# Reordering the second-layer score matmuls and retuning when TensorE resumes the weight-folding matmuls in the prologue

A Trainium2 kernel in raw Bass, reviewed for correctness before it was run.

## The reference

~~~python
import numpy as np
import jax
import jax.numpy as jnp
def _softmax(x, axis=-1):
    return jax.nn.softmax(x, axis=axis)
def _gelu(x):
    return jax.nn.gelu(x, approximate=True)
def _silu(x):
    return jax.nn.silu(x)
def _sigmoid(x):
    return jax.nn.sigmoid(x)
def _layernorm(x, axis=-1, eps=1e-05):
    m = jnp.mean(x, axis=axis, keepdims=True)
    v = jnp.var(x, axis=axis, keepdims=True)
    return (x - m) / jnp.sqrt(v + eps)
def _scatter_add(tgt, idx, src, axis=0):
    return tgt.at[idx].add(src)
def _segment_sum(src, seg, n):
    return jax.ops.segment_sum(src, seg, n)
kernel_name = 'mk_dlrm_tower_d1_rec_r8_939ece'
def setup_inputs(seed: int=0):
    np.random.seed(seed)
    _w = jnp.asarray
    def _rec_inputs():
        import jax
        import jax.numpy as jnp
        _tk = jax.random.key(seed)
        dense_ctx = jax.random.normal(jax.random.fold_in(_tk, 190), (512, 16), jnp.float32)
        ids = jnp.stack([jax.random.randint(jax.random.fold_in(_tk, 200 + f), (512,), 0, v, jnp.int32) for f, v in enumerate([1000, 125000, 12500, 125000, 1250, 125000, 12500, 1250, 125000, 1000, 125000, 12500, 1000, 125000, 1250, 1000, 125000, 12500, 1000, 12500, 1000, 1000, 1250, 1000, 1000, 1000])], axis=1)
        tbl_0 = 0.05 * jax.random.normal(jax.random.fold_in(_tk, 500 + 0), (1000, 32), jnp.float32)
        tbl_1 = 0.05 * jax.random.normal(jax.random.fold_in(_tk, 500 + 1), (125000, 32), jnp.float32)
        tbl_2 = 0.05 * jax.random.normal(jax.random.fold_in(_tk, 500 + 2), (12500, 32), jnp.float32)
        tbl_3 = 0.05 * jax.random.normal(jax.random.fold_in(_tk, 500 + 3), (125000, 32), jnp.float32)
        tbl_4 = 0.05 * jax.random.normal(jax.random.fold_in(_tk, 500 + 4), (1250, 32), jnp.float32)
        tbl_5 = 0.05 * jax.random.normal(jax.random.fold_in(_tk, 500 + 5), (125000, 32), jnp.float32)
        tbl_6 = 0.05 * jax.random.normal(jax.random.fold_in(_tk, 500 + 6), (12500, 32), jnp.float32)
        tbl_7 = 0.05 * jax.random.normal(jax.random.fold_in(_tk, 500 + 7), (1250, 32), jnp.float32)
        tbl_8 = 0.05 * jax.random.normal(jax.random.fold_in(_tk, 500 + 8), (125000, 32), jnp.float32)
        tbl_9 = 0.05 * jax.random.normal(jax.random.fold_in(_tk, 500 + 9), (1000, 32), jnp.float32)
        tbl_10 = 0.05 * jax.random.normal(jax.random.fold_in(_tk, 500 + 10), (125000, 32), jnp.float32)
        tbl_11 = 0.05 * jax.random.normal(jax.random.fold_in(_tk, 500 + 11), (12500, 32), jnp.float32)
        tbl_12 = 0.05 * jax.random.normal(jax.random.fold_in(_tk, 500 + 12), (1000, 32), jnp.float32)
        tbl_13 = 0.05 * jax.random.normal(jax.random.fold_in(_tk, 500 + 13), (125000, 32), jnp.float32)
        tbl_14 = 0.05 * jax.random.normal(jax.random.fold_in(_tk, 500 + 14), (1250, 32), jnp.float32)
        tbl_15 = 0.05 * jax.random.normal(jax.random.fold_in(_tk, 500 + 15), (1000, 32), jnp.float32)
        tbl_16 = 0.05 * jax.random.normal(jax.random.fold_in(_tk, 500 + 16), (125000, 32), jnp.float32)
        tbl_17 = 0.05 * jax.random.normal(jax.random.fold_in(_tk, 500 + 17), (12500, 32), jnp.float32)
        tbl_18 = 0.05 * jax.random.normal(jax.random.fold_in(_tk, 500 + 18), (1000, 32), jnp.float32)
        tbl_19 = 0.05 * jax.random.normal(jax.random.fold_in(_tk, 500 + 19), (12500, 32), jnp.float32)
        tbl_20 = 0.05 * jax.random.normal(jax.random.fold_in(_tk, 500 + 20), (1000, 32), jnp.float32)
        tbl_21 = 0.05 * jax.random.normal(jax.random.fold_in(_tk, 500 + 21), (1000, 32), jnp.float32)
        tbl_22 = 0.05 * jax.random.normal(jax.random.fold_in(_tk, 500 + 22), (1250, 32), jnp.float32)
        tbl_23 = 0.05 * jax.random.normal(jax.random.fold_in(_tk, 500 + 23), (1000, 32), jnp.float32)
        tbl_24 = 0.05 * jax.random.normal(jax.random.fold_in(_tk, 500 + 24), (1000, 32), jnp.float32)
        tbl_25 = 0.05 * jax.random.normal(jax.random.fold_in(_tk, 500 + 25), (1000, 32), jnp.float32)
        _rk = jax.random.fold_in(_tk, 7)
        W_top1 = 0.0606339 * jax.random.normal(jax.random.fold_in(_tk, 801), (272, 512), jnp.float32)
        W_top2 = 0.0441942 * jax.random.normal(jax.random.fold_in(_tk, 802), (512, 256), jnp.float32)
        W_top3 = 0.0625 * jax.random.normal(jax.random.fold_in(_tk, 803), (256, 1), jnp.float32)
        b_top1 = jnp.zeros((512,), jnp.float32)
        b_top2 = jnp.zeros((256,), jnp.float32)
        return (dense_ctx, ids, tbl_0, tbl_1, tbl_2, tbl_3, tbl_4, tbl_5, tbl_6, tbl_7, tbl_8, tbl_9, tbl_10, tbl_11, tbl_12, tbl_13, tbl_14, tbl_15, tbl_16, tbl_17, tbl_18, tbl_19, tbl_20, tbl_21, tbl_22, tbl_23, tbl_24, tbl_25, W_top1, b_top1, W_top2, b_top2, W_top3)
    dense_ctx, ids, tbl_0, tbl_1, tbl_2, tbl_3, tbl_4, tbl_5, tbl_6, tbl_7, tbl_8, tbl_9, tbl_10, tbl_11, tbl_12, tbl_13, tbl_14, tbl_15, tbl_16, tbl_17, tbl_18, tbl_19, tbl_20, tbl_21, tbl_22, tbl_23, tbl_24, tbl_25, W_top1, b_top1, W_top2, b_top2, W_top3 = _rec_inputs()
    def _L0_rec_setup():
        import jax, jax.numpy as jnp
        import numpy as np
        M_FIELDS = 26
        H1 = 128
        H2 = 128
        BATCH = 256
        EMB_K = 32
        def _cin_layer(x_prev, x0, W, b):
            return jnp.einsum('bik,bjk,hij->bhk', x_prev, x0, W) + b[None, :, None]
        key = jax.random.key(seed)
        k0, k1, k2, k3, k4 = jax.random.split(key, 5)
        inputs = jax.random.normal(k0, (BATCH, M_FIELDS, EMB_K), dtype=jnp.float32)
        W1 = jax.random.normal(k1, (H1, M_FIELDS, M_FIELDS), dtype=jnp.float32) * 0.05
        b1 = jax.random.normal(k2, (H1,), dtype=jnp.float32) * 0.05
        W2 = jax.random.normal(k3, (H2, H1, M_FIELDS), dtype=jnp.float32) * 0.05
        b2 = jax.random.normal(k4, (H2,), dtype=jnp.float32) * 0.05
        return {'inputs': inputs, 'W1': W1, 'b1': b1, 'W2': W2, 'b2': b2}
    _L0_rec_all = _L0_rec_setup()
    _L0_rec_in = {k: v for k, v in _L0_rec_all.items() if k in ('W1', 'b1', 'W2', 'b2')}
    del _L0_rec_all
    return {'dense_ctx': dense_ctx, 'ids': ids, 'tbl_0': tbl_0, 'tbl_1': tbl_1, 'tbl_2': tbl_2, 'tbl_3': tbl_3, 'tbl_4': tbl_4, 'tbl_5': tbl_5, 'tbl_6': tbl_6, 'tbl_7': tbl_7, 'tbl_8': tbl_8, 'tbl_9': tbl_9, 'tbl_10': tbl_10, 'tbl_11': tbl_11, 'tbl_12': tbl_12, 'tbl_13': tbl_13, 'tbl_14': tbl_14, 'tbl_15': tbl_15, 'tbl_16': tbl_16, 'tbl_17': tbl_17, 'tbl_18': tbl_18, 'tbl_19': tbl_19, 'tbl_20': tbl_20, 'tbl_21': tbl_21, 'tbl_22': tbl_22, 'tbl_23': tbl_23, 'tbl_24': tbl_24, 'tbl_25': tbl_25, 'W_top1': W_top1, 'b_top1': b_top1, 'W_top2': W_top2, 'b_top2': b_top2, 'W_top3': W_top3, 'L0_rec_W1': _L0_rec_in['W1'], 'L0_rec_b1': _L0_rec_in['b1'], 'L0_rec_W2': _L0_rec_in['W2'], 'L0_rec_b2': _L0_rec_in['b2']}
def reference(dense_ctx, ids, tbl_0, tbl_1, tbl_2, tbl_3, tbl_4, tbl_5, tbl_6, tbl_7, tbl_8, tbl_9, tbl_10, tbl_11, tbl_12, tbl_13, tbl_14, tbl_15, tbl_16, tbl_17, tbl_18, tbl_19, tbl_20, tbl_21, tbl_22, tbl_23, tbl_24, tbl_25, W_top1, b_top1, W_top2, b_top2, W_top3, L0_rec_W1, L0_rec_b1, L0_rec_W2, L0_rec_b2):
    import jax
    import jax.numpy as jnp
    def _L0_rec_ref(inputs, W1, b1, W2, b2):
        import jax, jax.numpy as jnp
        import numpy as np
        M_FIELDS = 26
        H1 = 128
        H2 = 128
        BATCH = 256
        EMB_K = 32
        def _cin_layer(x_prev, x0, W, b):
            return jnp.einsum('bik,bjk,hij->bhk', x_prev, x0, W) + b[None, :, None]
        x1 = _cin_layer(inputs, inputs, W1, b1)
        x2 = _cin_layer(x1, inputs, W2, b2)
        res = jnp.concatenate([x1, x2], axis=1)
        return jnp.sum(res, axis=-1)
    e = jnp.stack([tbl_0[ids[:, 0]], tbl_1[ids[:, 1]], tbl_2[ids[:, 2]], tbl_3[ids[:, 3]], tbl_4[ids[:, 4]], tbl_5[ids[:, 5]], tbl_6[ids[:, 6]], tbl_7[ids[:, 7]], tbl_8[ids[:, 8]], tbl_9[ids[:, 9]], tbl_10[ids[:, 10]], tbl_11[ids[:, 11]], tbl_12[ids[:, 12]], tbl_13[ids[:, 13]], tbl_14[ids[:, 14]], tbl_15[ids[:, 15]], tbl_16[ids[:, 16]], tbl_17[ids[:, 17]], tbl_18[ids[:, 18]], tbl_19[ids[:, 19]], tbl_20[ids[:, 20]], tbl_21[ids[:, 21]], tbl_22[ids[:, 22]], tbl_23[ids[:, 23]], tbl_24[ids[:, 24]], tbl_25[ids[:, 25]]], axis=1)
    z = _L0_rec_ref(e, L0_rec_W1, L0_rec_b1, L0_rec_W2, L0_rec_b2)
    z = z.reshape(z.shape[0], -1)
    h = jnp.concatenate([z, dense_ctx], axis=1)
    h = jnp.maximum(h @ W_top1 + b_top1, 0.0)
    h = jnp.maximum(h @ W_top2 + b_top2, 0.0)
    y = h @ W_top3
    return y
_drawn_inputs = setup_inputs
def setup_inputs(seed=0):
    import zlib
    import numpy as np
    out = dict(_drawn_inputs(seed))
    spreads = {'b_top1': (0.0, 0.8), 'b_top2': (0.0, 0.8)}
    factors = {'tbl_0': 8.0,
     'tbl_1': 8.0,
     'tbl_2': 8.0,
     'tbl_3': 8.0,
     'tbl_4': 8.0,
     'tbl_5': 8.0,
     'tbl_6': 8.0,
     'tbl_7': 8.0,
     'tbl_8': 8.0,
     'tbl_9': 8.0,
     'tbl_10': 8.0,
     'tbl_11': 8.0,
     'tbl_12': 8.0,
     'tbl_13': 8.0,
     'tbl_14': 8.0,
     'tbl_15': 8.0,
     'tbl_16': 8.0,
     'tbl_17': 8.0,
     'tbl_18': 8.0,
     'tbl_19': 8.0,
     'tbl_20': 8.0,
     'tbl_21': 7.69,
     'tbl_22': 8.0,
     'tbl_23': 8.0,
     'tbl_24': 8.0,
     'tbl_25': 8.0,
     'L0_rec_W1': 7.893,
     'L0_rec_W2': 3.924,
     'dense_ctx': 5.185}
    for name, (base, spread) in spreads.items():
        noise = np.random.default_rng([zlib.crc32(name.encode()), seed]).standard_normal(out[name].shape)
        drawn = base * np.exp(spread * noise) if base else spread * noise
        out[name] = jnp.asarray(drawn.astype(out[name].dtype))
    for name, factor in factors.items():
        out[name] = (out[name] * factor).astype(out[name].dtype)
    return out
~~~

## The kernel before

This version passed the check below.

~~~python
import concourse.bass as bass
from concourse import mybir
from concourse.alu_op_type import AluOpType as ALU
from contextlib import ExitStack
FIELDS, K, BATCH, HID = 26, 32, 512, 128
CHUNK = 128
CHUNKS = BATCH // CHUNK
QUADS = 4
GROUPS = CHUNK // QUADS
STARTS, SIZES = (0, 10, 18), (10, 8, 8)
D, E, F = 0, 1, 2
PARTS = (E, F, D)
ND, NE, NF = SIZES
TRI = [n * (n + 1) // 2 for n in SIZES]
ROWS_AT = (0, TRI[0], TRI[0] + TRI[1])
ONE = sum(TRI)
NY = ONE + 1
NEF = NE * NF
NX = NEF + NE + NF
CY = FIELDS + 1
CX = ND + 1
PCOLS = NY + NX
CROSS = NEF + ND * (NE + NF)
MROWS = CROSS // 2
DEEP = ND // 2
RCOLS = NY + CROSS
WRAP = tuple(n // 2 - 1 for n in SIZES)
EMB_AT = (0, ND + WRAP[0], ND + NE + WRAP[0] + WRAP[1])
EMB_COLS = FIELDS + sum(WRAP)
YB, XB = 4, 8
U1, U2 = 512, 256
def shift_row(part, s):
    n = SIZES[part]
    return ROWS_AT[part] + (s * n if s <= n // 2 else (n - s) * n + s)
def tower_kernel(nc, dense_t, ids, tables, w_top1, b_top1, w_top2, b_top2, w_top3, w1, b1, w2t, b2, out):
    f32, i32 = mybir.dt.float32, mybir.dt.int32
    ACT = mybir.ActivationFunctionType
    assert NY == 128 and NEF == 64 and NE == NF and CROSS == NE * (ND + NF) + NF * ND and ND % 2 == 0
    with ExitStack() as ctx:
        def sb(name, shape, dt=f32):
            return ctx.enter_context(nc.sbuf_tensor(name, shape, dt))
        def sem(name):
            return ctx.enter_context(nc.semaphore(name))
        def view(t, offset, dims, at=0, parts=128):
            row = 1
            for n in t.shape[1:]:
                row *= n
            return bass.AP(t, at * row + offset, [[row, parts]] + [list(d) for d in dims])
        ids_all = sb("ids_all", [128, CHUNKS, FIELDS], i32)
        rows = sb("rows", [128, FIELDS, K])
        emb = sb("emb", [128, GROUPS, EMB_COLS])
        blk = sb("blk", [128, GROUPS, QUADS, CY])
        prod = sb("prod", [128, GROUPS, PCOLS])
        t_y = sb("t_y", [NY, CY, CHUNK])
        t_x = sb("t_x", [128, 1 + DEEP, CHUNK])
        t_f = sb("t_f", [128, ND, CHUNK])
        w1_raw = sb("w1_raw", [128, FIELDS, FIELDS])
        wq = sb("wq", [128, FIELDS, FIELDS])
        w2 = sb("w2", [128, FIELDS, HID])
        wq_y = sb("wq_y", [128, NY])
        wq_cross = sb("wq_cross", [128, 3, CROSS])
        r = sb("r", [128, FIELDS, RCOLS])
        s_x = sb("s_x", [128, ND, NEF])
        v_y = sb("v_y", [NY, FIELDS, HID])
        v_x = sb("v_x", [2 * NEF, DEEP, HID])
        u_y = sb("u_y", [NY, HID])
        u_m = sb("u_m", [MROWS, 2, HID])
        m_x = sb("m_x", [MROWS, 2, CHUNK])
        ident = sb("ident", [128, 128])
        b2_col = sb("b2_col", [128, 1])
        kb2 = sb("kb2", [128, 1])
        z = sb("z", [128, 2, CHUNK])
        dense = sb("dense", [16, BATCH])
        wt1 = sb("wt1", [128, 2, U1])
        wt1d = sb("wt1d", [16, U1])
        bt1 = sb("bt1", [128, U1 // 128])
        wt2 = sb("wt2", [128, U1 // 128, U2])
        bt2 = sb("bt2", [128, U2 // 128])
        wt3 = sb("wt3", [128, U2 // 128])
        h1 = sb("h1", [128, U1 // 128, CHUNK])
        h2 = sb("h2", [128, U2 // 128, CHUNK])
        y = sb("y", [1, BATCH])
        bank = [ctx.enter_context(nc.psum_tensor(f"bank{n}", [128, 512], f32)) for n in range(8)]
        ps_y, ps_x = bank[0:2], bank[2:4]
        ps_z = bank[4:6]
        ps_h1 = (bank[6], bank[7], bank[4], bank[5])
        ps_h2, ps_out = (bank[6], bank[7]), bank[4]
        ids_loaded, w1_loaded, w2_loaded, b1_loaded = sem("ids_loaded"), sem("w1_loaded"), sem("w2_loaded"), sem("b1_loaded")
        mlp_loaded, b2_loaded = sem("mlp_loaded"), sem("b2_loaded")
        rows_in = [sem(f"rows_in{p}") for p in range(3)]
        rows_used = [sem(f"rows_used{p}") for p in range(3)]
        presets = sem("presets")
        ident_ready = sem("ident_ready")
        dve_done = sem("dve_done")
        wq_ready = sem("wq_ready")
        cross_mm, cross_out = sem("cross_mm"), sem("cross_out")
        cross_added = sem("cross_added")
        turned, turned_out = sem("turned"), sem("turned_out")
        kb2_ready = sem("kb2_ready")
        pairs_ready = sem("pairs_ready")
        blk_copied = sem("blk_copied")
        prod_ready = sem("prod_ready")
        y_mm, x_mm = sem("y_mm"), sem("x_mm")
        y_out, x_out = sem("y_out"), sem("x_out")
        z2_mm, z1_mm, z2_out, z1_out = sem("z2_mm"), sem("z1_mm"), sem("z2_out"), sem("z1_out")
        m_moved = sem("m_moved")
        h1_mm, h1_out, h2_mm, h2_out = sem("h1_mm"), sem("h1_out"), sem("h2_mm"), sem("h2_out")
        out_mm, out_out, stored = sem("out_mm"), sem("out_out"), sem("stored")
        NYB, NXB = GROUPS // YB, GROUPS // XB
        TURN_U = [("uy", 0, 1), ("um", 0, 2)]
        TURN_V = [("vy", n, min(4, FIELDS - n)) for n in range(0, FIELDS, 4)] + [("vx", n, min(4, DEEP - n)) for n in range(0, DEEP, 4)]
        U1T, U2T = U1 // 128, U2 // 128
        M_LOADS = (1 + ND) * 16
        CROSS_BANKS = 6
        TURN_BANKS = (6, 7) + (5, 4, 6, 7, 0, 1, 2, 3, 4)
        GATED = 5
        block = ctx.enter_context(nc.Block())
        @block.sync
        def _(sp):
            sp.dma_start(ids_all[:, :, :], ids.rearrange("(c p) f -> p c f", p=CHUNK)).then_inc(ids_loaded, 16)
            sp.dma_start(w1_raw[:, :, :], w1).then_inc(w1_loaded, 16)
            half = FIELDS // 2
            sp.dma_start(w2[:, 0:half, :], w2t[:, 0:half, :]).then_inc(w2_loaded, 16)
            sp.dma_start(w2[:, half:, :], w2t[:, half:, :]).then_inc(w2_loaded, 16)
            sp.dma_start(wt1[:, :, :], w_top1[0:2 * HID, :].rearrange("(t p) n -> p t n", p=128)).then_inc(mlp_loaded, 16)
            sp.dma_start(wt1d[:, :], w_top1[2 * HID:, :]).then_inc(mlp_loaded, 16)
            sp.dma_start(dense[:, :], dense_t).then_inc(mlp_loaded, 16)
            sp.dma_start(wt2[:, :, :], w_top2.rearrange("(t p) n -> p t n", p=128)).then_inc(mlp_loaded, 16)
            sp.dma_start(bt1[:, :], b_top1).then_inc(mlp_loaded, 16)
            sp.dma_start(bt2[:, :], b_top2).then_inc(mlp_loaded, 16)
            sp.dma_start(wt3[:, :], w_top3).then_inc(mlp_loaded, 16)
            def move_m(c, first):
                sp.wait_ge(x_out, NXB * (c + 1))
                if not first:
                    sp.wait_ge(z1_mm, c)
                sp.dma_start(m_x[0:NEF, 0, :], t_x[NEF:2 * NEF, 0, :]).then_inc(m_moved, 16)
                for j in range(ND):
                    n, row = divmod(NEF + j * (NE + NF), MROWS)
                    sp.dma_start(m_x[row:row + NE + NF, n, :], t_f[NEF:NX, j, :]).then_inc(m_moved, 16)
            move_m(0, True)
            with sp.Fori(1, CHUNKS) as c:
                move_m(c, False)
            sp.wait_ge(out_out, CHUNKS)
            sp.dma_start(out, y[:, :]).then_inc(stored, 16)
            sp.wait_ge(stored, 16)
        MLP_LOADS = 7 * 16
        @block.gpsimd
        def _(pool):
            pool.memset(ident[:, :], 0.0).then_inc(ident_ready, 1)
            pool.wait_ge(ident_ready, 1)
            pool.affine_select(out=ident[:, :], in_=ident[:, :], compare_op=ALU.not_equal, fill=1.0, base=0,
                               pattern=[[-1, 128]], channel_multiplier=1).then_inc(ident_ready, 1)
            pool.wait_ge(ids_loaded, 16)
            for c in range(CHUNKS):
                for p in PARTS:
                    if c > 0:
                        pool.wait_ge(rows_used[p], c)
                    for f in range(STARTS[p], STARTS[p] + SIZES[p]):
                        pool.indirect_dma_start(
                            rows[:, f, :], None, tables[f],
                            bass.IndirectOffsetOnAxis(ap=ids_all[:, c, f:f + 1], axis=0)).then_inc(rows_in[p], 16)
        def diagonal(part, s):
            return view(wq, STARTS[part] * (FIELDS + 1) + s, [(FIELDS + 1, SIZES[part] - s)])
        def blk_views(p, q):
            here = slice(32 * q, 32 * q + 32)
            return (blk[here, :, q, 1 + STARTS[p]:1 + STARTS[p] + SIZES[p]],
                    emb[here, :, EMB_AT[p]:EMB_AT[p] + SIZES[p]])
        @block.vector
        def _(dve):
            steps = [0]
            def settle(instruction):
                steps[0] += 1
                instruction.then_inc(dve_done, 1)
                dve.wait_ge(dve_done, steps[0])
            dve.wait_ge(w1_loaded, 16)
            settle(dve.tensor_tensor(wq[:, :, :], w1_raw[:, :, :], w1_raw[:, :, :].rearrange("p a b -> p b a"), ALU.add))
            settle(dve.tensor_copy(view(wq, 0, [(FIELDS + 1, FIELDS)]), view(w1_raw, 0, [(FIELDS + 1, FIELDS)])))
            d0, e0, f0 = STARTS
            for p in range(3):
                for s in range(SIZES[p]):
                    at = shift_row(p, s)
                    dve.tensor_copy(wq_y[:, at:at + SIZES[p] - s], diagonal(p, s))
            def block_of(out_t, offset, a0, na, c0, nc_):
                step = nc_
                if isinstance(offset, tuple):
                    offset, step = offset
                return dve.tensor_copy(view(out_t, offset, [(step, na), (1, nc_)]), wq[:, a0:a0 + na, c0:c0 + nc_])
            block_of(wq_cross, 0, e0, NE, f0, NF)
            block_of(wq_cross, NEF, d0, ND, e0, NE + NF)
            block_of(wq_cross, (CROSS, ND + NF), e0, NE, d0, ND)
            block_of(wq_cross, (CROSS + ND, ND + NF), e0, NE, f0, NF)
            block_of(wq_cross, CROSS + NE * (ND + NF), f0, NF, d0, ND)
            block_of(wq_cross, 2 * CROSS, f0, NF, d0, ND + NE)
            block_of(wq_cross, 2 * CROSS + NF * (ND + NE), e0, NE, d0, ND).then_inc(wq_ready, 1)
            settle(dve.memset(blk[:, :, :, :], 0.0))
            for q in range(QUADS):
                dve.memset(blk[32 * q:32 * q + 32, :, q, 0:1], 1.0)
            dve.memset(prod[:, :, ONE:ONE + 1], 1.0).then_inc(presets, 1)
            def products(c, first):
                for p in PARTS:
                    at, size = STARTS[p], SIZES[p]
                    dve.wait_ge(rows_in[p], 16 * size * (c + 1))
                    col = EMB_AT[p]
                    if not first:
                        dve.wait_ge(blk_copied, 2 * c)
                    dve.transpose(emb[:, :, col + size:col + size + WRAP[p]].rearrange("p g f -> p f g"),
                                  rows[:, at:at + WRAP[p], :])
                    dve.transpose(emb[:, :, col:col + size].rearrange("p g f -> p f g"),
                                  rows[:, at:at + size, :]).then_inc(rows_used[p], 1)
                    dve.wait_ge(rows_used[p], c + 1)
                    if p == PARTS[0] and not first:
                        dve.wait_ge(y_mm, NYB * c)
                    if p == D:
                        for q in range(QUADS):
                            dve.tensor_copy(*blk_views(p, q))
                    n, rows_at, gs = size, ROWS_AT[p], (EMB_COLS, GROUPS)
                    shifts = (n + 1) // 2
                    last = dve.tensor_tensor(view(prod, rows_at, [(PCOLS, GROUPS), (n, shifts), (1, n)]),
                                             view(emb, col, [gs, (0, shifts), (1, n)]),
                                             view(emb, col, [gs, (1, shifts), (1, n)]), ALU.mult)
                    if n % 2 == 0:
                        last = dve.tensor_tensor(prod[:, :, rows_at + n * shifts:rows_at + n * shifts + n // 2],
                                                 emb[:, :, col:col + n // 2], emb[:, :, col + n // 2:col + n], ALU.mult)
                    if p == F:
                        dve.tensor_tensor(view(prod, NY, [(PCOLS, GROUPS), (NF, NE), (1, NF)]),
                                          view(emb, EMB_AT[E], [gs, (1, NE), (0, NF)]),
                                          view(emb, EMB_AT[F], [gs, (0, NE), (1, NF)]), ALU.mult)
                        last = dve.tensor_copy(view(prod, NY + NEF, [(PCOLS, GROUPS), (NE, 2), (1, NE)]),
                                               view(emb, EMB_AT[E], [gs, (EMB_AT[F] - EMB_AT[E], 2), (1, NE)]))
                        last.then_inc(pairs_ready, 1)
                last.then_inc(prod_ready, 1)
            products(0, True)
            dve.wait_ge(cross_out, FIELDS)
            other, single = NY, NY + NEF
            wide = ND + NE
            def add_cross(which):
                for s in range(which, ND):
                    rows_at = shift_row(D, s)
                    dst = view(r, e0 * RCOLS + rows_at, [(1, ND - s), (RCOLS, NE + NF)])
                    src = single + ((s * RCOLS) if which == 0 else s * (NE + NF))
                    dve.tensor_tensor(dst, dst, view(r, src, [(RCOLS + NE + NF, ND - s), (1, NE + NF)]), ALU.add)
                part_row = ROWS_AT[F] - ROWS_AT[E]
                part_src = NE * RCOLS
                for s in range(which, NE):
                    rows_at, n = shift_row(E, s), NE - s
                    src = e0 * RCOLS + other + ((s * RCOLS) if which == 0 else s * wide)
                    dst = view(r, rows_at, [(part_row, 2), (1, n), (RCOLS, ND)])
                    dve.tensor_tensor(dst, dst, view(r, src, [(part_src, 2), (RCOLS + wide, n), (1, ND)]), ALU.add)
                    dst = view(r, f0 * RCOLS + rows_at, [(part_row - part_src, 2), (1, n), (RCOLS, NE)])
                    dve.tensor_tensor(dst, dst, view(r, src + ND, [(part_src, 2), (RCOLS + wide, n), (1, NE)]), ALU.add)
                dst = view(r, NY, [(NF, NE), (1, NF), (RCOLS, ND)])
                tail = NY + NE * wide
                if which == 0:
                    src = view(r, f0 * RCOLS + tail, [(ND, NE), (RCOLS, NF), (1, ND)])
                else:
                    src = view(r, e0 * RCOLS + tail, [(RCOLS, NE), (ND, NF), (1, ND)])
                sum_t = dst if which == 0 else view(s_x, 0, [(NF, NE), (1, NF), (NEF, ND)])
                return dve.tensor_tensor(sum_t, dst, src, ALU.add)
            settle(add_cross(0))
            add_cross(1).then_inc(cross_added, 1)
            with dve.Fori(1, CHUNKS) as c:
                products(c, False)
        @block.scalar
        def _(act):
            act.dma_start(wq_y[:, ONE:ONE + 1], b1).then_inc(b1_loaded, 16)
            act.dma_start(b2_col[:, :], b2).then_inc(b2_loaded, 16)
            act.wait_ge(b2_loaded, 16)
            act.activation(kb2[:, :], b2_col[:, :], ACT.Copy, scale=float(K)).then_inc(kb2_ready, 1)
            act.wait_ge(kb2_ready, 1)
            def turn_out(turns, first):
                for n, (what, c0, m) in enumerate(turns):
                    dst = {"uy": None, "um": u_m, "vx": v_x, "vy": v_y}[what]
                    src = bank[TURN_BANKS[first + n]]
                    act.wait_ge(turned, first + n + 1)
                    if what == "uy":
                        ins = act.activation(u_y[:, :], src[0:NY, 0:HID], ACT.Copy)
                    else:
                        ins = act.activation(dst[:, c0:c0 + m, :].rearrange("p c h -> p (c h)"),
                                             src[0:dst.shape[0], 0:m * HID], ACT.Copy)
                    ins.then_inc(turned_out, 1)
            def blk_copy(c, first):
                for p in (E, F):
                    act.wait_ge(rows_used[p], c + 1)
                    if not first:
                        act.wait_ge(y_mm, NYB * c)
                    for q in range(QUADS):
                        ins = act.activation(*blk_views(p, q), ACT.Copy)
                    ins.then_inc(blk_copied, 1)
            def t_out(c, between=None):
                for n in range(NYB):
                    if between:
                        between(c - 1, n)
                    act.wait_ge(y_mm, NYB * c + n + 1)
                    act.activation(
                        view(t_y, n * YB, [(32, QUADS), (CHUNK, CY), (1, YB)], parts=NY),
                        view(ps_y[n % 2], 0, [(CY, QUADS), (1, CY), (QUADS * CY, YB)], parts=NY),
                        ACT.Copy).then_inc(y_out, 1)
                    if n < NXB:
                        m = n
                        act.wait_ge(x_mm, NXB * c + m + 1)
                        for dst, first_slot, first_col, step, cols, at, src_at, parts in (
                                (t_x, 0, 0, 2, 1 + DEEP, NEF, 0, NEF),
                                (t_x, 1, 1, 2, DEEP, 0, 0, NEF),
                                (t_f, 0, 1, 1, ND, NEF, NEF, NE + NF)):
                            ins = act.activation(
                                view(dst, first_slot * CHUNK + m * XB, [(32, QUADS), (CHUNK, cols), (1, XB)], at, parts),
                                view(ps_x[m % 2], first_col, [(CX, QUADS), (step, cols), (QUADS * CX, XB)], src_at, parts),
                                ACT.Copy)
                        ins.then_inc(x_out, 1)
            def z_out(c, which, mm, done, bias):
                act.wait_ge(mm, c + 1)
                if bias is None:
                    act.activation(z[:, which, :], ps_z[which][:, 0:CHUNK], ACT.Copy).then_inc(done, 1)
                else:
                    act.activation(z[:, which, :], ps_z[which][:, 0:CHUNK], ACT.Identity, bias=bias).then_inc(done, 1)
            def relu(c, tiles, mm, done, dst, src, bias):
                for t in range(tiles):
                    act.wait_ge(mm, tiles * c + t + 1)
                    act.activation(dst[:, t, :], src[t][:, 0:CHUNK], ACT.Relu,
                                   bias=bias[:, t:t + 1]).then_inc(done, 1)
            def out_copy(c):
                act.wait_ge(out_mm, c + 1)
                act.activation(y[0:1, bass.ts(c, CHUNK)], ps_out[0:1, 0:CHUNK], ACT.Copy).then_inc(out_out, 1)
            def perceptron(c, step):
                if step == 0:
                    relu(c, U1T, h1_mm, h1_out, h1, ps_h1, bt1)
                    relu(c, U2T, h2_mm, h2_out, h2, ps_h2, bt2)
                if step == 2:
                    out_copy(c)
            for c in range(FIELDS):
                act.wait_ge(cross_mm, c + 1)
                act.activation(r[:, c, :], bank[c % CROSS_BANKS][:, 0:RCOLS], ACT.Copy).then_inc(cross_out, 1)
                if c == FIELDS - GATED - 1:
                    turn_out(TURN_U, 0)
                    act.wait_ge(presets, 1)
                    blk_copy(0, True)
            t_out(0)
            turn_out(TURN_V, len(TURN_U))
            blk_copy(1, False)
            act.wait_ge(mlp_loaded, MLP_LOADS)
            z_out(0, 0, z1_mm, z1_out, None)
            z_out(0, 1, z2_mm, z2_out, kb2[:, 0:1])
            with act.Fori(1, CHUNKS - 1) as c:
                t_out(c, perceptron)
                blk_copy(c + 1, False)
                z_out(c, 0, z1_mm, z1_out, None)
                z_out(c, 1, z2_mm, z2_out, kb2[:, 0:1])
            t_out(CHUNKS - 1, perceptron)
            z_out(CHUNKS - 1, 0, z1_mm, z1_out, None)
            z_out(CHUNKS - 1, 1, z2_mm, z2_out, kb2[:, 0:1])
            for step in range(NYB):
                perceptron(CHUNKS - 1, step)
        @block.tensor
        def _(pe):
            part_of = [p for p in range(3) for _ in range(SIZES[p])]
            pe.wait_ge(wq_ready, 1)
            pe.wait_ge(w2_loaded, 32)
            pe.wait_ge(b1_loaded, 16)
            busy = {4: (turned_out, 2), 6: (y_out, NYB), 8: (x_out, NXB), 10: (turned_out, 4)}
            def turn(turns, first):
                for n, (what, c0, m) in enumerate(turns):
                    at = first + n
                    if at in busy:
                        pe.wait_ge(*busy[at])
                    ps = bank[TURN_BANKS[at]]
                    for j in range(m):
                        if what == "uy":
                            src = wq_y[:, :]
                        elif what == "um":
                            src = wq_cross[:, D, j * MROWS:(j + 1) * MROWS]
                        elif what == "vy":
                            src = r[:, c0 + j, 0:NY]
                        else:
                            src = view(s_x, 2 * (c0 + j) * NEF, [(1, 2 * NEF)])
                        ins = pe.transpose(ps[0:{"um": MROWS}.get(what, 128), j * HID:(j + 1) * HID], src, ident[:, :])
                    ins.then_inc(turned, 1)
            def t_matmuls(c, first, between=None):
                pe.wait_ge(prod_ready, c + 1)
                pe.wait_ge(blk_copied, 2 * (c + 1))
                for n in range(NYB):
                    if between:
                        between(c - 1, n)
                    if not first or n >= 2:
                        pe.wait_ge(y_out, NYB * c + n - 1)
                    for j in range(YB):
                        g = n * YB + j
                        ins = pe.matmul(ps_y[n % 2][0:NY, j * QUADS * CY:(j + 1) * QUADS * CY], prod[:, g, 0:NY],
                                        blk[:, g, :, :].rearrange("p q c -> p (q c)"), start=True, stop=True)
                    ins.then_inc(y_mm, 1)
                    if n < NXB:
                        m = n
                        if not first or m >= 2:
                            pe.wait_ge(x_out, NXB * c + m - 1)
                        for j in range(XB):
                            g = m * XB + j
                            ins = pe.matmul(ps_x[m % 2][0:NX, j * QUADS * CX:(j + 1) * QUADS * CX], prod[:, g, NY:],
                                            blk[:, g, :, 0:CX], start=True, stop=True)
                        ins.then_inc(x_mm, 1)
            def z_matmuls(c, first):
                pe.wait_ge(y_out, NYB * (c + 1))
                if not first:
                    pe.wait_ge(z2_out, c)
                for j in range(FIELDS):
                    if first and j % 4 == 0:
                        pe.wait_ge(turned_out, len(TURN_U) + j // 4 + 1)
                    pe.matmul(ps_z[1][:, 0:CHUNK], v_y[:, j, :], t_y[:, 1 + j, :], start=(j == 0), stop=False)
                if first:
                    pe.wait_ge(turned_out, len(TURN_U) + len(TURN_V))
                else:
                    pe.wait_ge(out_out, c)
                pe.matmul(ps_z[0][:, 0:CHUNK], u_y[:, :], t_y[:, 0, :], start=True, stop=False)
                pe.wait_ge(m_moved, M_LOADS * (c + 1))
                for j in range(2):
                    ins = pe.matmul(ps_z[0][:, 0:CHUNK], u_m[:, j, :], m_x[:, j, :], start=False, stop=(j == 1))
                ins.then_inc(z1_mm, 1)
                pe.wait_ge(x_out, NXB * (c + 1))
                for j in range(DEEP):
                    ins = pe.matmul(ps_z[1][:, 0:CHUNK], v_x[:, j, :], t_x[:, 1 + j, :], start=False, stop=(j == DEEP - 1))
                ins.then_inc(z2_mm, 1)
            def mlp1(c):
                pe.wait_ge(z1_out, c + 1)
                for tiles in (range(2), range(2, U1T)):
                    for t in tiles:
                        ps = ps_h1[t][:, 0:CHUNK]
                        pe.matmul(ps, wt1d[:, t * 128:(t + 1) * 128], dense[:, bass.ts(c, CHUNK)], start=True, stop=False)
                        pe.matmul(ps, wt1[:, 0, t * 128:(t + 1) * 128], z[:, 0, :], start=False, stop=False)
                    if tiles[0] == 0:
                        pe.wait_ge(z2_out, c + 1)
                    for t in tiles:
                        pe.matmul(ps_h1[t][:, 0:CHUNK], wt1[:, 1, t * 128:(t + 1) * 128], z[:, 1, :],
                                  start=False, stop=True).then_inc(h1_mm, 1)
            def mlp2(c):
                for t in range(U2T):
                    for k in range(U1T):
                        if t == 0:
                            pe.wait_ge(h1_out, U1T * c + k + 1)
                        ins = pe.matmul(ps_h2[t][:, 0:CHUNK], wt2[:, k, t * 128:(t + 1) * 128],
                                        h1[:, k, :], start=(k == 0), stop=(k == U1T - 1))
                    ins.then_inc(h2_mm, 1)
            def mlp3(c):
                for k in range(U2T):
                    pe.wait_ge(h2_out, U2T * c + k + 1)
                    ins = pe.matmul(ps_out[0:1, 0:CHUNK], wt3[:, k:k + 1], h2[:, k, :], start=(k == 0), stop=(k == U2T - 1))
                ins.then_inc(out_mm, 1)
            def perceptron(c, step):
                if step == 1:
                    mlp3(c)
            for c in range(FIELDS):
                if c == FIELDS - GATED:
                    pe.wait_ge(ident_ready, 2)
                    turn(TURN_U, 0)
                    pe.wait_ge(pairs_ready, 1)
                if c >= CROSS_BANKS:
                    pe.wait_ge(cross_out, c - CROSS_BANKS + 1)
                ps = bank[c % CROSS_BANKS]
                pe.matmul(ps[:, 0:NY], w2[:, c, :], wq_y[:, :], start=True, stop=True)
                pe.matmul(ps[:, NY:RCOLS], w2[:, c, :], wq_cross[:, part_of[c], :], start=True, stop=True).then_inc(cross_mm, 1)
            pe.wait_ge(cross_out, FIELDS)
            t_matmuls(0, True)
            pe.wait_ge(cross_added, 1)
            turn(TURN_V, len(TURN_U))
            pe.wait_ge(mlp_loaded, MLP_LOADS)
            z_matmuls(0, True)
            with pe.Fori(1, CHUNKS) as c:
                pe.wait_ge(pairs_ready, c + 1)
                mlp1(c - 1)
                mlp2(c - 1)
                t_matmuls(c, False, perceptron)
                z_matmuls(c, False)
            mlp1(CHUNKS - 1)
            mlp2(CHUNKS - 1)
            mlp3(CHUNKS - 1)
def kernel(**inputs):
    import numpy as np
    import concourse.bacc as bacc
    from concourse.bass_utils import run_bass_kernel_spmd
    nc = bacc.Bacc("TRN2", target_bir_lowering=False, num_devices=1)
    laid_out = {
        "dense_t": np.ascontiguousarray(np.transpose(inputs["dense_ctx"])),
        "ids": np.ascontiguousarray(inputs["ids"]),
        "w_top1": np.ascontiguousarray(inputs["W_top1"]),
        "b_top1": np.ascontiguousarray(np.transpose(np.reshape(inputs["b_top1"], (4, 128)))),
        "w_top2": np.ascontiguousarray(inputs["W_top2"]),
        "b_top2": np.ascontiguousarray(np.transpose(np.reshape(inputs["b_top2"], (2, 128)))),
        "w_top3": np.ascontiguousarray(np.transpose(np.reshape(inputs["W_top3"], (2, 128)))),
        "w1": np.ascontiguousarray(inputs["L0_rec_W1"]),
        "b1": np.ascontiguousarray(np.reshape(inputs["L0_rec_b1"], (128, 1))),
        "w2t": np.ascontiguousarray(np.transpose(inputs["L0_rec_W2"], (1, 2, 0))),
        "b2": np.ascontiguousarray(np.reshape(inputs["L0_rec_b2"], (128, 1))),
    }
    for f in range(FIELDS):
        laid_out[f"tbl_{f}"] = np.ascontiguousarray(inputs[f"tbl_{f}"])
    dram = {name: nc.dram_tensor(name, a.shape, mybir.dt.from_np(a.dtype), kind="ExternalInput").ap()
            for name, a in laid_out.items()}
    out = nc.dram_tensor("scores", (1, BATCH), mybir.dt.float32, kind="ExternalOutput").ap()
    tower_kernel(nc, dram["dense_t"], dram["ids"], [dram[f"tbl_{f}"] for f in range(FIELDS)],
                 dram["w_top1"], dram["b_top1"], dram["w_top2"], dram["b_top2"], dram["w_top3"],
                 dram["w1"], dram["b1"], dram["w2t"], dram["b2"], out)
    result = run_bass_kernel_spmd(nc, [laid_out], core_ids=[0])
    return np.reshape(result.results[0]["scores"], (BATCH, 1))
~~~

## The change

The change shortens the TensorE critical path at the start of the kernel and at the end of each chunk. The z2 accumulation now begins with the `v_x` terms, whose inputs are ready first, then adds the `v_y` terms. The last four `v_y` matmuls are kept back to cover the ScalarE evacuation of z1. In the prologue nine folding matmuls rather than five are held back, and they are released when most of the D-field gathers have arrived, so that TensorE runs without a gap into the first chunk's products.

~~~diff
--- before.py
+++ after.py
@@ -112,9 +112,9 @@
         U1T, U2T = U1 // 128, U2 // 128
         M_LOADS = (1 + ND) * 16
         CROSS_BANKS = 6
         TURN_BANKS = (6, 7) + (5, 4, 6, 7, 0, 1, 2, 3, 4)
-        GATED = 5
+        GATED = 9
         block = ctx.enter_context(nc.Block())
         @block.sync
         def _(sp):
             sp.dma_start(ids_all[:, :, :], ids.rearrange("(c p) f -> p c f", p=CHUNK)).then_inc(ids_loaded, 16)
@@ -396,28 +396,31 @@
                             ins = pe.matmul(ps_x[m % 2][0:NX, j * QUADS * CX:(j + 1) * QUADS * CX], prod[:, g, NY:],
                                             blk[:, g, :, 0:CX], start=True, stop=True)
                         ins.then_inc(x_mm, 1)
             def z_matmuls(c, first):
-                pe.wait_ge(y_out, NYB * (c + 1))
-                if not first:
-                    pe.wait_ge(z2_out, c)
-                for j in range(FIELDS):
-                    if first and j % 4 == 0:
-                        pe.wait_ge(turned_out, len(TURN_U) + j // 4 + 1)
-                    pe.matmul(ps_z[1][:, 0:CHUNK], v_y[:, j, :], t_y[:, 1 + j, :], start=(j == 0), stop=False)
+                pe.wait_ge(x_out, NXB * (c + 1))
                 if first:
                     pe.wait_ge(turned_out, len(TURN_U) + len(TURN_V))
                 else:
+                    pe.wait_ge(z2_out, c)
+                for j in range(DEEP):
+                    pe.matmul(ps_z[1][:, 0:CHUNK], v_x[:, j, :], t_x[:, 1 + j, :], start=(j == 0), stop=False)
+                pe.wait_ge(y_out, NYB * (c + 1))
+                def z2_from_y(columns):
+                    for j in columns:
+                        ins = pe.matmul(ps_z[1][:, 0:CHUNK], v_y[:, j, :], t_y[:, 1 + j, :],
+                                        start=False, stop=(j == FIELDS - 1))
+                    return ins
+                late = FIELDS - 4
+                z2_from_y(range(late))
+                if not first:
                     pe.wait_ge(out_out, c)
                 pe.matmul(ps_z[0][:, 0:CHUNK], u_y[:, :], t_y[:, 0, :], start=True, stop=False)
                 pe.wait_ge(m_moved, M_LOADS * (c + 1))
                 for j in range(2):
                     ins = pe.matmul(ps_z[0][:, 0:CHUNK], u_m[:, j, :], m_x[:, j, :], start=False, stop=(j == 1))
                 ins.then_inc(z1_mm, 1)
-                pe.wait_ge(x_out, NXB * (c + 1))
-                for j in range(DEEP):
-                    ins = pe.matmul(ps_z[1][:, 0:CHUNK], v_x[:, j, :], t_x[:, 1 + j, :], start=False, stop=(j == DEEP - 1))
-                ins.then_inc(z2_mm, 1)
+                z2_from_y(range(late, FIELDS)).then_inc(z2_mm, 1)
             def mlp1(c):
                 pe.wait_ge(z1_out, c + 1)
                 for tiles in (range(2), range(2, U1T)):
                     for t in tiles:
@@ -448,9 +451,9 @@
             for c in range(FIELDS):
                 if c == FIELDS - GATED:
                     pe.wait_ge(ident_ready, 2)
                     turn(TURN_U, 0)
-                    pe.wait_ge(pairs_ready, 1)
+                    pe.wait_ge(rows_in[D], 16 * (ND - 3))
                 if c >= CROSS_BANKS:
                     pe.wait_ge(cross_out, c - CROSS_BANKS + 1)
                 ps = bank[c % CROSS_BANKS]
                 pe.matmul(ps[:, 0:NY], w2[:, c, :], wq_y[:, :], start=True, stop=True)
~~~

## The check

The check is the build for the chip, then a run in the instruction-level simulator with its race detector on. The run must end, and the outputs must be finite and agree with the reference within bounds. The ways it can end:

A. it passes
B. a data race: two accesses to the same memory (SBUF, PSUM or DRAM) that nothing orders, a PSUM bank conflict among them
C. a semaphore race: a wait that different increments can meet, or an increment or clear that is not ordered with a wait and can change what the wait sees
D. deadlock or hang: instructions wait on each other for ever, whether the build finds the cycle, the simulator stops, or the run times out
E. NaN or inf turns up in an output or on the way
F. wrong values: finite, but they differ from the reference by more than the check allows
G. a read of memory that was never written or still holds another tile's data, or an access out of bounds
H. the build refuses the kernel: no space, an operand or instruction that the hardware rules do not allow, or a check of the builder such as low-precision accumulation
I. the chip stops the program with an error

## The review, before the run

**z2 group, bank 5.** The group now opens with `v_x[:, 0]` under `start=(j == 0)` and closes at `stop=(j == FIELDS - 1)`. All 5 + 26 matmuls write the same 128 x 128 region, and only one start is issued. z1 accumulates in bank 4, so neither start clears the other's written-bits. Only the order of the fp32 sum changes.

**Bank 5 reuse.**
- On the first trip, `turned_out` must reach 2 + 9 = 11 before the first `v_x` matmul. That covers the turn in bank 5, the last turn in bank 4, and the evacuation of `v_x`, `v_y`, `u_y` and `u_m`. The dropped per-four waits are subsumed.
- On later trips, `pe.wait_ge(z2_out, c)` precedes the start. The h1 tile in bank 5 was already drained, because `mlp2` waits on all four `h1_out`.

**Bank 4 reuse.** On later trips `out_out >= c` still stands before the `u_y` matmul. On the first trip the 11-count wait now comes earlier. Safe.

**Operands.** `x_out >= 4(c+1)` precedes the reads of `t_x`, and `y_out >= 8(c+1)` precedes the reads of `t_y`. ScalarE overwrites both only after a later `y_mm`/`x_mm`, which follows these matmuls in TensorE order. `m_x` keeps `m_moved >= 176(c+1)` before its reads and `z1_mm` before its overwrite.

**Counts.** `z1_mm` and `z2_mm` each still rise once per chunk, z1 first, in the order in which ScalarE's two `z_out` calls wait. `z2_from_y` returns its last matmul, so the increment sits on column 25.

**GATED = 9, deadlock.**
- TensorE turns U before cross matmul 17. ScalarE expects it after copying cross 16, which needs `cross_mm >= 17`, already issued by then.
- ScalarE then stalls in `blk_copy(0, True)` for the E and F transposes. These depend only on the gathers and on VectorE.
- TensorE at c = 17 needs `cross_out >= 12`. At c = 22 it needs 17, which ScalarE has already given. No cycle.
- Chunk 0's D gathers wait only on `ident_ready`, which Pool's own memset raises, and on `ids_loaded`, so the new gate is eventually met.

**Removed gate.** `pe.wait_ge(pairs_ready, 1)` protected no data on its own. Reads of `prod` and `blk` are ordered by `prod_ready` and `blk_copied`. The loop's `pairs_ready >= c + 1` is still counted correctly.

**New gate: least trust.** `pe.wait_ge(rows_in[D], 16 * (ND - 3))` waits for 112. Pool issues ten `indirect_dma_start` gathers for D back to back, each adding 16 to `rows_in[D]`, for a total of 160. Nothing stands between them, so all ten can be in flight together.

Any seven of the ten complete increments can make 112, and partial completions can too. The Trainium skill's DMA page says that completion is not FIFO. It also says that two in-flight DMAs sharing a semaphore can satisfy a count before the earlier one has landed. The wait therefore has no definite set of predecessors.

Every other DMA wait in this kernel asks for the full outstanding total:
- `w2_loaded` at 32 for two loads.
- `mlp_loaded` at 112 for seven loads.
- `m_moved` at 176 per chunk.
- VectorE's own `rows_in[p]` at `16 * size * (c + 1)`, with the next chunk's gathers held by `rows_used`.

Intermediate waits elsewhere, such as `cross_out` and `y_out`, are on semaphores raised by one engine in program order. The 112 wait is the only partial count over concurrent producers.

TensorE's wait is also not ordered before chunk 1's D gathers, which are released by VectorE's `rows_used[D]` alone.

TensorE reads no `rows` bytes behind this gate, so values and memory ordering are unaffected. A detector that judges the semaphore itself would still report it. It would pass only if gathers on one Pool queue are taken as completing in order, or if the detector looks only at memory.

**Other.** Shapes, dtypes, allocations and instruction forms are unchanged. No new uninitialised reads.

Chances: A 28%, B 3%, C 62%, D 2%, E 0.5%, F 2%, G 1%, H 1%, I 0.5%.

Forecast: C

## The result

The version failed with a semaphore race.

~~~text
SemaphoreRace: PE (I-987) waits for semaphore $106 rows_in0 >= 112, which can be met by Pool (I-160) (incremented it to 16), Pool (I-163) (incremented it to 32), Pool (I-166) (incremented it to 48), Pool (I-169) (incremented it to 64), Pool (I-172) (incremented it to 80), Pool (I-175) (incremented it to 96), Pool (I-178) (incremented it to 112) and also by Pool (I-169) (incremented it to 64), Pool (I-172) (incremented it to 80), Pool (I-175) (incremented it to 96), Pool (I-178) (incremented it to 112), Pool (I-181) (incremented it to 128), Pool (I-184) (incremented it to 144), Pool (I-187) (incremented it to 160): on hardware the wait may pass after either.
~~~

## The repair

A later version passed the same check. Against the failing version:

~~~diff
--- before.py
+++ after.py
@@ -90,6 +90,7 @@
         rows_in = [sem(f"rows_in{p}") for p in range(3)]
         rows_used = [sem(f"rows_used{p}") for p in range(3)]
         presets = sem("presets")
+        near = sem("near")
         ident_ready = sem("ident_ready")
         dve_done = sem("dve_done")
         wq_ready = sem("wq_ready")
@@ -113,6 +114,7 @@
         M_LOADS = (1 + ND) * 16
         CROSS_BANKS = 6
         TURN_BANKS = (6, 7) + (5, 4, 6, 7, 0, 1, 2, 3, 4)
+        WARM_AT = 5
         GATED = 9
         block = ctx.enter_context(nc.Block())
         @block.sync
@@ -159,6 +161,8 @@
                         pool.indirect_dma_start(
                             rows[:, f, :], None, tables[f],
                             bass.IndirectOffsetOnAxis(ap=ids_all[:, c, f:f + 1], axis=0)).then_inc(rows_in[p], 16)
+                        if c == 0 and f == STARTS[D] + WARM_AT - 1:
+                            pool.nop(nofuse=True).then_inc(near, 1)
         def diagonal(part, s):
             return view(wq, STARTS[part] * (FIELDS + 1) + s, [(FIELDS + 1, SIZES[part] - s)])
         def blk_views(p, q):
@@ -452,7 +456,7 @@
                 if c == FIELDS - GATED:
                     pe.wait_ge(ident_ready, 2)
                     turn(TURN_U, 0)
-                    pe.wait_ge(rows_in[D], 16 * (ND - 3))
+                    pe.wait_ge(near, 1)
                 if c >= CROSS_BANKS:
                     pe.wait_ge(cross_out, c - CROSS_BANKS + 1)
                 ps = bank[c % CROSS_BANKS]
~~~

## Which parts matter

Each of these was run through the same check:

- only the part of the repair at lines 93 to 93 (from `ident_ready = sem("ident_ready")`) of the failing version: failed with a semaphore race, as before
- only the part of the repair at lines 116 to 116 (from `GATED = 9`) of the failing version: failed with a semaphore race, as before
- the repair without its part at lines 162 to 162 (from `def diagonal(part, s):`) of the failing version: deadlocked ("DeadlockException: Deadlock detected! / simulate(): machine quiescent with 29 timeline(s) still parked — deadlock: /   core 0 I-271: parked on SemWait { wait: SyncWait { sync_type: semaphore, id: 110, ant_name: Some("rows_used1"), wait_mode: sem_ge_imm, wait_value: Some(2), wait_reg: None }, receive_overhead_ns: 8 }")
- the repair without its part at lines 455 to 455 (from `pe.wait_ge(rows_in[D], 16 * (ND - 3))`) of the failing version: failed with a semaphore race, as before

## Why

The fault is the new wait in TensorE's folding loop, `pe.wait_ge(rows_in[D], 16 * (ND - 3))`. With `ND` equal to 10 it asks for 7 × 16 = 112.

Pool raises that semaphore in the gather loop, where each `pool.indirect_dma_start(...)` ends in `.then_inc(rows_in[p], 16)`. For D, which is part 0 and so `rows_in0` in the message, chunk 0 issues ten gathers. No wait stands between them: `pool.wait_ge(rows_used[p], c)` comes before the loop over `f`, and applies only when `c > 0`. The ten increments in the message, from 16 to 160, are these ten gathers: ten times 16 is chunk 0's whole total.

The gathers can be in flight together, and nothing in the code fixes the order in which they finish. Any seven give 112. The tool prints two such sets: the first seven, at totals 16 to 112, and the last seven, at totals 64 to 160. The second set is the case in which the first three gathers are still outstanding. The wait therefore does not say which gathers came before it, and the tool rejects it.

VectorE waits on the same semaphore without complaint in the passing versions. It asks for `16 * size * (c + 1)`, which is 160 in chunk 0, so all ten must finish. Chunk 1's D gathers are held until `rows_used[D]` rises, which VectorE does only after that wait.

The repair replaces the wait with `pe.wait_ge(near, 1)`. In Pool's stream it adds `pool.nop(nofuse=True).then_inc(near, 1)` after the gather with `f == STARTS[D] + WARM_AT - 1` in chunk 0, the fifth D gather. `near` has one increment in the whole program, so only one event can meet the wait.

The runs of parts separate the roles:
- Without the replacement at line 455 the same race returns, so that line removes the fault.
- Without the part at line 162 nothing raises `near`, and the run deadlocks. In code order TensorE stops before cross matmul 17. ScalarE then stops at `cross_mm` 18, and VectorE stops at `dve.wait_ge(cross_out, FIELDS)` after chunk 0's products. `rows_used[1]` stays at 1, and Pool, having issued chunk 1, parks at chunk 2's first wait, for 2. That agrees with the printed park on `rows_used1`.
- The declaration of `near` and the constant `WARM_AT` each leave the race in place when added alone. They supply the semaphore and the position that the other two parts use.

`GATED = 9` and the reordered `z_matmuls` stay in the passing version, so neither causes the fault.

This cures the race rather than hiding it, because the new wait has one definite predecessor. It is a weaker statement, however. The nop marks that Pool has passed the fifth D gather, not that any row has landed. That is enough here because TensorE reads no gathered rows behind the gate. Chunk 0's products are ordered by `pe.wait_ge(prod_ready, c + 1)` and `pe.wait_ge(blk_copied, 2 * (c + 1))`.

Waiting for `16 * ND`, or deleting the gate, should also remove the race; neither was run. The evidence does not show what the gate does to the running time, nor whether `nofuse=True` is needed.

## On a chip

By the code, the values would not suffer: the wait protects no data, and `prod_ready` and `blk_copied` order TensorE's reads of chunk 0's products, so only the moment at which TensorE resumes could vary. The Trainium skill's page "DMA: Bandwidth & Descriptors" says that DMAs in flight on one semaphore can fill an intermediate count without the earlier ones having landed, so the ambiguity itself is real on hardware. Nothing shown ran on a chip.

## The review in hindsight

The forecast was right, and for the reason the tool gave. The deciding step was to compute 16 × 7 = 112 against a total of 160, and to see that "Nothing stands between them, so all ten can be in flight together." Comparing that wait with every other DMA wait, each of which asks for the full outstanding total, showed it to be the only partial count over concurrent producers.

One supporting remark is true but added nothing to the case. The review says that the wait "is also not ordered before chunk 1's D gathers". Those gathers are released by `rows_used[D]`, which rises only after VectorE has seen all 160. They cannot help to reach 112 ahead of chunk 0's ten, and the message lists only those ten.

The 28% left for a pass rested on whether gathers on one Pool queue might be taken as completing in order, or whether the detector looks only at memory. The message shows that neither holds for this checker. The review's statements that the new `z_matmuls` order and `GATED = 9` are safe agree with the repaired version, which keeps both and passes.

## What to carry to other kernels

When a change adds a wait on a semaphore raised by several DMAs, compare its value with the count that has certainly been reached before, plus all increments that can be in flight together at that point. A value between the two can be met by different subsets, and the race detector rejected such a wait here even though it guards no data. If the wait is only a timing hint, give it its own semaphore with a single increment from one instruction. Remember that an increment on a nop, with no wait or drain between the transfer and it, marks a place in the issuing stream, not the landing of a transfer.
